# A change to a kernel

A Trainium2 kernel in raw Bass. Each change is traced through the code before it is run; then its result is given, and at the end why.

## The inputs

The reference program's inputs, by name, type and shape:

~~~text
x: float32 [6250, 128]
src: int32 [100000]
dst: int32 [100000]
edge_attr_64: float32 [100000, 64]
edge_weight: float32 [100000]
L1_gnn_ln_g: float32 [128]
L1_gnn_ln_b: float32 [128]
L1_gnn_W_l: float32 [128, 128]
L1_gnn_b_l: float32 [128]
L1_gnn_W_r: float32 [128, 128]
L1_gnn_b_r: float32 [128]
L1_gnn_att: float32 [8, 16]
L1_gnn_bias: float32 [128]
L2_gnn_W1: float32 [320, 128]
L2_gnn_b1: float32 [128]
L2_gnn_W2: float32 [128, 128]
L2_gnn_b2: float32 [128]
L2_gnn_Wn: float32 [128, 128]
L2_gnn_bn: float32 [128]
L2_gnn_gamma: float32 [128]
L2_gnn_beta: float32 [128]
L3_gnn_w_self: float32 [128, 128]
L3_gnn_b_self: float32 [128]
L3_gnn_w_neigh: float32 [128, 128]
L3_gnn_b_neigh: float32 [128]
L3_gnn_w_id: float32 [128, 128]
L3_gnn_b_id: float32 [128]
L3_gnn_a_low: float32 [128, 1]
L3_gnn_ab_low: float32 [1]
L3_gnn_a_high: float32 [128, 1]
L3_gnn_ab_high: float32 [1]
L3_gnn_a_id: float32 [128, 1]
L3_gnn_ab_id: float32 [1]
~~~

## The kernel

This version passes the check below. Parts that the changes do not touch are left out, as marked.

~~~python
from contextlib import ExitStack
import concourse.bass as bass
from concourse import mybir
F32 = mybir.dt.float32
I32 = mybir.dt.int32
U32 = mybir.dt.uint32
BF16 = mybir.dt.bfloat16
ALU = mybir.AluOpType
ACT = mybir.ActivationFunctionType
AX_X = mybir.AxisListType.X
NODES, EDGES, D, REL, HEADS = 6250, 100000, 128, 64, 8
P = 128
# ... lines 13 to 20 left out
TP = NT // CH
NB = -(-NODES // P)
NPAD = NB * P
BT = 7
NBAT = NB // BT
# ... lines 26 to 34 left out
EPS = 1e-5
SLOT, WEIGHT, FIRST, HI, LO = range(5)
assert NT * P >= EDGES and NB % BT == 0 and NT % CH == 0 and QB % RING == 0 and ZROW < PROWS
def gnn_program(nc, x, src_e, dst_t, prev_t, next_t, dst_e, last_row, weight_e, rel_t,
                ln_g, ln_b, W_l, b_l, W_r, b_r, att, bias,
# ... lines 40 to 42 left out
    with ExitStack() as ctx:
        def sb(name, shape, dt=F32):
            return ctx.enter_context(nc.sbuf_tensor(name, shape, dt))
        def sem(name):
            return ctx.enter_context(nc.semaphore(name))
# ... lines 48 to 83 left out
        biasg_b, b2_b, gamma_b, beta_b = (sb(n, [P, D]) for n in ("biasg_b", "b2_b", "gamma_b", "beta_b"))
# ... lines 85 to 103 left out
        slope = sb("slope", [P, 2, QE])
        hid = sb("hid", [P, 2, QE])
        alpha_s = sb("alpha_s", [P, 2, TQ * HEADS])
        fwd = sb("fwd", [TQ * HEADS, P])
        seg_max = sb("seg_max", [TQ * HEADS, 2, P])
        shifted = sb("shifted", [P, 2, TQ * HEADS])
        ex = sb("ex", [P, 2, TQ * HEADS])
        msg = sb("msg", [P, 2, TQ, ROWW])
        part_s = sb("part_s", [P, 2, TQ, ROWW])
        cmax = work[0:HEADS, 0:3 * NT].rearrange("p (k t) -> p k t", k=3)
        cexp = sb("cexp", [TP, 4, CH, HEADS])
        nidx = sb("nidx", [P, BT], I32)
        xidx = sb("xidx", [P, BT], I32)
        agg = sb("agg", [P, BT, ROWW])
        y7, x7, h7 = (sb(n, [P, BT, D]) for n in ("y7", "x7", "h7"))
        ht7, nt7 = sb("ht7", [P, BT, D]), sb("nt7", [P, BT, D])
        out7 = sb("out7", [P, BT, 2 * D])
        tails = agg[0:TP]
        heads = out7[0:TP].rearrange("p b f -> p (b f)")[:, 0:CH * ROWW].rearrange("p (c f) -> p c f", f=ROWW)
        own = work[:, 0:NB * D].rearrange("p (j f) -> p j f", f=D)
        mix = work[:, NB * D:NB * D + BT * 2 * D].rearrange("p (b f) -> p b f", f=2 * D)
# ... lines 125 to 134 stand in the diff
        htot = sb("htot", [NB, 2])
        def tview(k, dt=F32):
            v = work[0:TP, k * CH * P:(k + 1) * CH * P]
            return (v if dt == F32 else v.bitcast(dt)).rearrange("p (c e) -> p c e", e=P)
        dti, dpi, dni = tview(0, I32), tview(1, I32), tview(2, I32)
        dtf, dpf, dnf = tview(3), tview(4), tview(5)
        chg, loc, lastf = tview(6), tview(7), tview(8)
        lrank, slotf, sloti = tview(9), tview(10), tview(11, I32)
        zeros = sb("zeros", [P, ROWW])
        def nview(buf, parts=P, dt=F32):
            v = buf[0:parts].rearrange("p b f -> p (b f)")
            return v if dt == F32 else v.bitcast(dt)
        dst_ei, wcol = nview(y7, dt=I32)[:, 0:NT], nview(x7)[:, 0:NT]
        lrow_i, lrow = nview(h7, TP, I32)[:, 0:NT], nview(ht7, TP)[:, 0:NT]
        hilo_i = nview(out7, dt=I32)[:, 0:2 * NT].rearrange("p (k t) -> p k t", k=2)
        lrank_b = nview(nt7, TP, BF16)[:, 0:CH * P].rearrange("p (c e) -> p c e", e=P)
        tsm = sb("tsm", [TP, 12, CH])
        rank0_s = sb("rank0_s", [TP, CH], I32)
        tail0_i = sb("tail0_i", [TP, 2, CH], I32)
        xr0_i = sb("xr0_i", [NB, P], I32)
        bank = [ctx.enter_context(nc.psum_tensor(f"bank{i}", [P, 512], F32)) for i in range(8)]
# ... lines 156 to 159 left out
        tables_in, src_in, x_in, weights_in = (sem(n) for n in ("tables_in", "src_in", "x_in", "weights_in"))
        consts_made, zeros_made, zeroed = sem("consts_made"), sem("zeros_made"), sem("zeroed")
        prep_pe, prep_dve, rows_ready, rows_saved, rank0_in = (
            sem(n) for n in ("prep_pe", "prep_dve", "rows_ready", "rows_saved", "rank0_in"))
        pool_step = sem("pool_step")
        gathered = [sem(f"gathered{s}") for s in range(RING)]
        src_idx_ready = sem("src_idx_ready")
        partial_done, partial_copied = sem("partial_done"), sem("partial_copied")
        partial_stored = [sem(f"partial_stored{r}") for r in range(2)]
        onehot_ready = sem("onehot_ready")
        hist_ready, hist_done, hist_pe, hist_dve = (sem(n) for n in ("hist_ready", "hist_done", "hist_pe", "hist_dve"))
        loaded = {l: [sem(f"loaded{l}_{s}") for s in range(RING)] for l in (1, 2)}
        expanded = {l: sem(f"expanded{l}") for l in (1, 2)}
        onehot_t_ready = {l: sem(f"onehot_t_ready{l}") for l in (1, 2)}
        slope_ready, leaky_ready, alpha_done, alpha_copied, alpha_t_done, scan_done, max_t_done = (
            sem(n) for n in ("slope_ready", "leaky_ready", "alpha_done", "alpha_copied", "alpha_t_done",
                             "scan_done", "max_t_done"))
        shift_ready, ex_ready, weighted = (sem(n) for n in ("shift_ready", "ex_ready", "weighted"))
        hidden_ready, hidden_used, messages_ready = (sem(n) for n in ("hidden_ready", "hidden_used", "messages_ready"))
        tails_in, last_tails_in, heads_in, chain_pe, chain_dve, chain_act, chain_out = (
            sem(n) for n in ("tails_in", "last_tails_in", "heads_in", "chain_pe", "chain_dve", "chain_act", "chain_out"))
        node_idx_ready, node_rows = sem("node_idx_ready"), sem("node_rows")
        var_ready, std_ready = sem("var_ready"), sem("std_ready")
        norm_ready, xt_done, xt_copied, z_done, node_out = (
            sem(n) for n in ("norm_ready", "xt_done", "xt_copied", "z_done", "node_out"))
# ... lines 185 to 191 stand in the diff
        def uses(n, q, ring):
            return (QB // ring) * n + q // ring
        def sweep(eng, stages, span=1, beside=None):
            most = max(lead for _, lead in stages)
            for i in range(-most, 0):
                for stage, lead in stages:
                    if i + lead >= 0:
                        stage(0, i + lead)
            turns = NIT // span
            with eng.Fori(0, turns - 1) as m:
                for q in range(span * QB):
                    for stage, lead in stages:
                        stage(m * span, q + lead)
                    if beside is not None:
                        beside(m, q)
            for q in range(span * QB):
                for stage, lead in stages:
                    if q + lead < span * QB:
                        stage(NIT - span, q + lead)
                if beside is not None:
                    beside(turns - 1, q)
# ... lines 213 to 215 left out
        def states(b):
            return xa[:, bass.ds(b * BT, BT), :]
# ... lines 218 to 226 left out
        def _(sp):
# ... lines 228 to 234 left out
            loads = [
# ... lines 236 to 239 left out
                (biasg_b[:], bcast(bias, P)), (b2_b[:], bcast(b2, P)), (gamma_b[:], bcast(gamma, P)), (beta_b[:], bcast(beta, P)),
# ... lines 241 to 248 left out
            for to, of in loads:
                sp.dma_start(to, of).then_inc(weights_in, 16)
# ... lines 251 to 258 left out
            for k, of in ((0, loc), (1, lastf)):
                for c in range(CH):
                    sp.dma_start(pen_d[c * TP * HEADS:(c + 1) * TP * HEADS, k * P:(k + 1) * P].rearrange(
                        "(p h) e -> p h e", h=HEADS), of[:, c, :].unsqueeze(1).broadcast_to([TP, HEADS, P])
# ... lines 263 to 268 left out
            for to in (xr_d, b_d):
                sp.dma_start(to[0:XROWS, :].rearrange("(p r) f -> p r f", p=P),
                             zeros[:, 0:D].unsqueeze(1).broadcast_to([P, XROWS // P, D])).then_inc(zeroed, 16)
            sp.wait_ge(rows_saved, 16 * (2 + 2 * CH))
            def store_node_rows(to, layer):
                with sp.Fori(0, NBAT) as b:
                    sp.wait_ge(node_out, NBAT * layer + b + 2)
                    sp.dma_start(to[bass.ds(b * (BT * P), BT * P), :].rearrange("(j k) f -> k j f", k=P),
                                 out7[:, :, 0:D]).then_inc(rows_stored, 16)
            def load_windows(l, by_rank):
                def stage(n, q):
                    i, s = n * QB + q, q % RING
                    sp.wait_ge(expanded[l], i + 1)
                    _, first = nc.values_load_multi_w_load_instructions(
                        rank0[0:1, bass.ds(i * TQ, TQ)], engines=[mybir.EngineType.SP], min_val=0, max_val=NPAD,
                        skip_runtime_bounds_check_because="a rank is below the number of nodes")
                    for t in range(TQ):
                        sp.dma_start(win[:, s * TQ + t, :], by_rank[bass.ds(first[t], P), :]).then_inc(loaded[l][s], 16)
# ... lines 287 to 293 left out
            with sp.Fori(0, NBAT) as b:
                sp.wait_ge(state_ready, b + 1)
                sp.dma_start(x3_d[bass.ds(b * (BT * P), BT * P), :].rearrange("(j k) f -> k j f", k=P),
                             x7[:]).then_inc(state_stored, 16)
            with sp.Fori(0, NBAT) as b:
                sp.wait_ge(out_ready, b + 1)
                sp.dma_start(out[bass.ds(b * (BT * P), BT * P), :].rearrange("(j k) f -> k j f", k=P),
                             x7[:]).then_inc(out_stored, 16)
            sp.wait_ge(out_stored, 16 + 16 * NBAT)
            sp.wait_ge(rows_stored, 16 + 32 * NBAT)
            sp.wait_ge(state_stored, 16 + 16 * NBAT)
# ... lines 305 to 307 left out
        def _(pool):
# ... lines 309 to 334 left out
            def gather_quads(l, table):
                with pool.Fori(0, NIT) as n:
# ... lines 337 to 345 left out
            def chain(l):
                w = part_d[l].shape[1]
                early = (CH - 1) * TP
                def rows_in(buf, idx, c, of, done):
                    pool.indirect_dma_start(buf[:, c, 0:w], None, of,
                                            bass.IndirectOffsetOnAxis(idx[:, c:c + 1].bitcast(U32), 0)).then_inc(done, 16)
# ... lines 352 to 379 left out
            def rank_rows_out(l, to, b):
                pool.wait_ge(node_out, NBAT * l + b + 2)
                pool.sem_inc(pool_step, 1)
                for r in range(BT):
                    pool.indirect_dma_start(to, bass.IndirectOffsetOnAxis(xidx[:, r:r + 1].bitcast(U32), 0),
                                            out7[:, r, D:2 * D], None).then_inc(rank_scattered, 16)
            for l, table in enumerate((x, xl_d, a_d, x3_d)):
                if l in (1, 2):
                    pool.wait_ge(rows_stored, 16 + 16 * NBAT * l)
                if l == 3:
                    pool.wait_ge(state_stored, 16 + 16 * NBAT)
                gather_quads(l, table)
                chain(l)
                if l < 2:
# ... lines 394 to 396 left out
                    with pool.Fori(0, NBAT - 2) as b:
# ... lines 398 to 401 left out
                else:
                    with pool.Fori(0, NBAT) as b:
                        node_rows_in(l, b)
        OWN_BANKS = (2, 3, 5, 7)
        @block.tensor
        def _(pe):
            def mm(to, lhsT, rhs, start=True, stop=True):
                return nc.tensor.matmul(to, lhsT, rhs, start=start, stop=stop, skip_group_check=True)
            def flip(to, src, stop=True):
                k = src.shape[0]
                return nc.tensor.matmul(to, src, ident[0:k, 0:k], start=True, stop=stop, is_transpose=True,
# ... lines 413 to 432 left out
            def sum_partials(l, rhs_of, rhs_ready):
                def stage(n, q):
# ... lines 435 to 437 left out
                    if rhs_ready is None:
# ... lines 439 to 448 left out
            def count(n, q):
# ... lines 450 to 459 left out
            def chain_sums(l):
                w, per = (D + HEADS, 3) if l == 1 else (D, 4)
                for c2 in range(CH):
                    if l != 1:
                        tails_ready(l, c2)
                    to = bank[c2 // per][0:TP, (c2 % per) * w:(c2 % per + 1) * w]
                    for c in range(c2 + 1):
                        last = mm(to, chain_m[:, c2 * (c2 + 1) // 2 + c, :], tails[:, c, 0:w],
# ... lines 468 to 474 left out
            def project(layer, w_cat, bias_row, width, per, wait_rows, src):
                with pe.Fori(0, NBAT) as b:
                    done = NBAT * layer + b
                    wait_rows(b)
                    pe.wait_ge(xt_copied, done + 1)
                    to_columns(src, D, 0).then_inc(xt_done, 1)
                    pe.wait_ge(xt_copied, done + 2)
                    if layer < 2:
                        pe.wait_ge(node_out, done + 1)
                    else:
                        pe.wait_ge(u_read, b + 1)
                    for r in range(BT):
                        to = bank[2 + r // per][:, (r % per) * width:(r % per + 1) * width]
                        last = mm(to, ht7[:, r, :], w_cat, stop=bias_row is None)
                        if bias_row is not None:
                            last = mm(to, ones_b[:], bias_row, start=False)
                    last.then_inc(z_done, 1)
            sweep(pe, [(sum_partials(0, gathered_rhs, None), 0), (count, 0)])
# ... lines 493 to 502 left out
            project(0, w_lr[:], b_lr_parts, 2 * D, 2, lambda b: pe.wait_ge(norm_ready, b + 1), h7)
            def expand_gat(n, q):
# ... lines 505 to 509 left out
                for t in range(TQ):
                    to = bank[r][:, t * P:(t + 1) * P]
                    flip(to, g[:, s * TQ + t, :], stop=False)
                    last = mm(to, win[:, s * TQ + t, :], onehot_t[:, r, t * P:(t + 1) * P], start=False)
# ... lines 514 to 545 left out
            project(1, w_ab[:], None, 2 * D, 2, lambda b: pe.wait_ge(norm_ready, NBAT + b + 1), h7)
            def expand_mlp(n, q):
# ... lines 548 to 552 left out
                for t in range(TQ):
                    to = bank[r][:, t * P:(t + 1) * P]
                    flip(to, g[:, s * TQ + t, :], stop=False)
                    mm(to, w1c[:], rel[:, s, t * P:(t + 1) * P], start=False, stop=False)
                    last = mm(to, win[:, s * TQ + t, :], onehot_t[:, r, t * P:(t + 1) * P], start=False)
# ... lines 558 to 569 left out
            def own_projections(b, q):
                if q == STEP_FLIP:
                    pe.wait_ge(norm_ready, 2 * NBAT + b + 1)
                    pe.wait_ge(xt_copied, 3 * NBAT + b + 1)
                    to_columns(x7, D, 0).then_inc(xt_done, 1)
                if q == STEP_PROJECT:
                    pe.wait_ge(xt_copied, 3 * NBAT + b + 2)
                    for r in range(BT):
                        to = bank[OWN_BANKS[r // 2]][:, (r % 2) * 2 * D:(r % 2 + 1) * 2 * D]
                        mm(to, ht7[:, r, :], w_x[:], stop=False)
                        last = mm(to, ones[0:1, :], b_x[:], start=False)
# ... lines 581 to 583 left out
            with pe.Fori(0, NBAT) as b:
                pe.wait_ge(norm_ready, 3 * NBAT + b + 1)
                pe.wait_ge(xt_copied, 4 * NBAT + b + 1)
                to_columns(h7, D, 0).then_inc(xt_done, 1)
                pe.wait_ge(xt_copied, 4 * NBAT + b + 2)
                pe.wait_ge(mix_copied, b + 1)
                for r in range(BT):
                    to = bank[4 + r // 2][:, (r % 2) * 2 * D:(r % 2 + 1) * 2 * D]
                    mm(to, ht7[:, r, :], w_n[:], stop=False)
                    for k in range(2):
                        mm(to[:, k * D:(k + 1) * D], ident[:], own[:, bass.ds(b * BT + r, 1), :].rearrange("p o f -> p (o f)"),
                           start=False, stop=False)
                    last = mm(to, ones_b[:], b_n_parts, start=False)
                last.then_inc(mix_done, 1)
        @block.scalar
        def _(act):
# ... lines 600 to 604 left out
            for s in (xt_copied, node_out, applied):
                act.sem_inc(s, 1)
            for s in partial_stored + [rows_stored, state_stored, out_stored]:
# ... lines 608 to 627 left out
                    act.dma_start(part_d[l][bass.ds(i * QE, QE), :].rearrange("(t s) f -> s t f", s=P),
                                  part_s[:, r, :, 0:w]).then_inc(partial_stored[r], 16)
                return stage
            def refill(used, ahead):
                def stage(n, q):
                    i, s = n * QB + q, q % RING
                    act.wait_ge(used, i + 1 + ahead)
                    nc.scalar.copy(srcq[:, s * TQ:(s + 1) * TQ],
                                   srct[:, bass.ds(i * TQ + RING * TQ, TQ)]).then_inc(src_idx_ready, 1)
                return stage
            def load_columns(l):
                def stage(n, q):
                    i, s = n * QB + q, q % RING
                    act.wait_ge(expanded[l], i + 1)
                    if l == 1:
                        act.wait_ge(scan_done, i + 1)
                    act.dma_start(lrb[:, s, :], bcast(lrank_d[bass.ds(i * TQ, TQ), :].rearrange("t e -> (t e)"), P)
                                  ).then_inc(loaded[l][s], 16)
                    if l == 1:
                        act.dma_start(pen[:, s, :, :].rearrange("p k e -> p (k e)"),
                                      pen_d[bass.ds(i * TQ * HEADS, TQ * HEADS), :]).then_inc(loaded[l][s], 16)
# ... lines 649 to 657 stand in the diff
                if layer < 3:
                    act.wait_ge(z_done, done + 1)
                nc.scalar.copy(ht7[:, 0:4, :], bank[0][:, :].rearrange("p (r n) -> p r n", n=P))
                return nc.scalar.copy(ht7[:, 4:BT, :], bank[1][:, 0:3 * P].rearrange("p (r n) -> p r n", n=P))
            def rows_out(layer, b):
                done = NBAT * layer + b
                act.wait_ge(z_done, done + 2)
                act.wait_ge(rows_stored, 16 + 16 * done)
                if not (isinstance(done, int) and done == 0):
                    act.wait_ge(rank_scattered, 16 * BT * done)
                for k in range(4):
                    c = 2 if k < 3 else 1
                    nc.scalar.copy(out7[:, 2 * k:2 * k + c, :],
                                   bank[2 + k][:, 0:c * 2 * D].rearrange("p (r f) -> p r f", f=2 * D))
                nc.scalar.copy(xidx[:], node_xr[:, bass.ds(b * BT, BT)]).then_inc(node_out, 1)
            def project_out(layer, roots):
                def batch_roots(b):
                    for k in range(roots):
                        root((0, 2 * NBAT)[layer] + roots * b + k)
                def step(b):
                    batch_roots(b + 1)
                    rows_out(layer, b)
                    columns_out(layer, b + 1).then_inc(xt_copied, 1)
                batch_roots(0)
                columns_out(layer, 0).then_inc(xt_copied, 1)
                step(0)
                with act.Fori(1, NBAT - 1) as b:
# ... lines 685 to 696 left out
                i, r = n * QB + q, q % 2
                act.wait_ge(alpha_done, i + 3)
                act.wait_ge(shift_ready, i + 1)
                nc.scalar.copy(alpha_s[:, r, :], bank[2][:, 0:TQ * HEADS]).then_inc(alpha_copied, 1)
            def exponentials(n, q):
                i, r = n * QB + q, q % 2
                act.wait_ge(shift_ready, i + 3)
                act.wait_ge(weighted, i + 1)
                nc.scalar.activation(ex[:, r, :], shifted[:, r, :], ACT.Exp).then_inc(ex_ready, 1)
            sweep(act, [(slopes, 4), (copy_scores, 3), (put_partials(1), 0), (refill(weighted, 2), 1),
                        (load_columns(1), RING + 1), (exponentials, 2)])
            act.wait_ge(chain_dve, 4)
            nc.scalar.activation(cexp[:, 0], cexp[:, 0], ACT.Exp)
            nc.scalar.activation(cexp[:, 1], cexp[:, 1], ACT.Exp)
            nc.scalar.activation(cexp[:, 2], cexp[:, 2], ACT.Exp).then_inc(chain_act, 1)
            project_out(1, 1)
            def hidden(n, q):
                i, r = n * QB + q, q % 2
                act.wait_ge(expanded[2], i + 1 + RING)
                act.wait_ge(hidden_used, i + 1)
                nc.scalar.activation(hid[:, r, :], bank[r][:, :], ACT.Relu, bias=b1c[:, 0:1]).then_inc(hidden_ready, 1)
# ... lines 718 to 741 stand in the diff
                if k == 0:
                    nc.scalar.activation(z[:, 2, :], z[:, 1, :], ACT.Sqrt).then_inc(exp_ready, 1)
                else:
                    nc.scalar.activation(z[:, 2, :], z[:, 1, :], ACT.Exp, scale=(1.0, -1.0)[k - 1]).then_inc(exp_ready, 1)
            def own_columns(b, q):
                if q == STEP_COLUMNS:
                    columns_out(3, b).then_inc(xt_copied, 1)
                if q == STEP_SPLIT:
                    act.wait_ge(z_done, 3 * NBAT + b + 2)
                    act.wait_ge(mix_read, b + 1)
                    for k in range(4):
                        c = 2 if k < 3 else 1
                        z = bank[OWN_BANKS[k]][:, 0:c * 2 * D].rearrange("p (r f) -> p r f", f=2 * D)
                        nc.scalar.copy(own[:, bass.ds(b * BT + 2 * k, c), :], z[:, :, 0:D])
                        nc.scalar.activation(y7[:, 2 * k:2 * k + c, :], z[:, :, D:], ACT.Relu)
                    act.drain()
                    nc.scalar.activation(h7[:], y7[:], ACT.Square).then_inc(split_ready, 1)
                for k, at in enumerate((STEP_ROOT, STEP_EXP, STEP_EXP2)):
                    if q == at:
                        gate(z_id, k, 3 * b + k)
            sweep(act, [(refill(partial_done, 3 * NQ + 2), 0), (put_partials(3), 0)], 2, own_columns)
            def mix_rows(b):
                act.wait_ge(mix_done, b + 1)
                act.wait_ge(mix_read, NBAT + b + 1)
                for k in range(4):
                    c = 2 if k < 3 else 1
                    last = nc.scalar.activation(mix[:, 2 * k:2 * k + c, :],
                                                bank[4 + k][:, 0:c * 2 * D].rearrange("p (r f) -> p r f", f=2 * D), ACT.Relu)
                last.then_inc(mix_copied, 1)
            def squares(b):
                act.drain()
                nc.scalar.activation(mix_sq[:], mix, ACT.Square).then_inc(square_ready, 1)
            def gates(b):
# ... lines 775 to 790 stand in the diff
                mix_step(b)
            mix_step(NBAT - 1)
            root(5 * NBAT + NBAT - 1)
            results(NBAT - 1)
        @block.vector
        def _(dve):
            v = nc.vector
            dve.sem_inc(leaky_ready, 2)
            dve.sem_inc(scan_done, RING)
            for s in (shift_ready, weighted, messages_ready):
                dve.sem_inc(s, 2)
            for s in (u_read, mix_read):
                dve.sem_inc(s, 1)
            v.memset(zeros[:], 0.0).then_inc(zeros_made, 1)
            dve.wait_ge(consts_made, 1)
            v.tensor_copy(iota_row[:], iota_i[:])
            v.tensor_copy(iota_col[:], iota_ci[:])
            dve.wait_ge(tables_in, 16 * 6)
            v.tensor_copy(dtf, dti)
            v.tensor_copy(dpf, dpi)
            v.tensor_copy(dnf, dni)
# ... lines 812 to 836 left out
            v.tensor_tensor(tsm[:, 4, :], tsm[:, 3, :], bank[4][0:TP, CH:2 * CH], ALU.subtract)
# ... lines 838 to 859 left out
            v.scalar_tensor_tensor(out=tsm[:, 6, :], in0=tsm[:, 5, :], scalar=float(P), in1=tsm[:, 9, :],
                                   op0=ALU.add, op1=ALU.subtract)
# ... lines 862 to 885 left out
                    last.then_inc(onehot_ready, 1)
                return stage
            def hist_one_hots(n, q):
                i, r = n * QB + q, q % 2
                dve.wait_ge(hist_done, i + 1)
                for t in range(TQ):
                    v.tensor_scalar(hi1[:, r, t, :], iota_row[:, 0:NB], crec[:, r, t, HI:HI + 1], None, ALU.is_equal)
                    last = v.tensor_scalar(lo1[:, r, t, :], iota_row[:], crec[:, r, t, LO:LO + 1], None, ALU.is_equal)
                last.then_inc(hist_ready, 1)
            def transposed_one_hots(l, per_quad):
                def stage(n, q):
                    i, r, s = n * QB + q, q % 2, q % RING
                    dve.wait_ge(loaded[l][s], 16 * per_quad * (uses(n, q, RING) + 1))
                    dve.wait_ge(expanded[l], i + 1 + RING - 2)
                    v.tensor_scalar(onehot_t[:, r, :], lrb[:, s, :], iota_col[:, 0:1], None,
                                    ALU.is_equal).then_inc(onehot_t_ready[l], 1)
                return stage
            def chain_out_of_psum(l):
                for k in range(2):
                    dve.wait_ge(chain_pe, {0: 1, 2: 6, 3: 8}[l] + k)
# ... lines 906 to 939 stand in the diff
            def bc7(v2):
                return v2.unsqueeze(1).broadcast_to([P, BT, D])
            sweep(dve, [(one_hots(0), 0), (hist_one_hots, 0)])
            dve.wait_ge(weights_in, 16 * N_WEIGHTS)
            v.tensor_copy(lnb3[:], lnb[:, 0:1].broadcast_to([P, 3])).then_inc(prep_dve, 1)
            for c2 in range(CH):
                for c in range(c2 + 1):
                    v.tensor_scalar(chain_m[:, c2 * (c2 + 1) // 2 + c, :], lrow[:, c2 * TP:(c2 + 1) * TP],
                                    dtf[:, c, P - 1:P], None, ALU.is_equal)
            dve.drain()
            for c in range(CH):
                k = c * (c + 1) // 2 + c
                v.tensor_tensor(chain_m[:, k, :], chain_m[:, k, :], trieq[0:TP, 0:TP], ALU.mult)
            v.memset(penc[:], -BIG)
            dve.drain()
            v.tensor_tensor(penc[:, 0, 1:], lrow[0:HEADS, 1:], lrow[0:HEADS, 0:NT - 1], ALU.not_equal)
            v.tensor_tensor(penc[:, 1, 0:NT - 1], lrow[0:HEADS, 1:], lrow[0:HEADS, 0:NT - 1], ALU.not_equal)
            dve.drain()
            v.tensor_scalar(penc[:, 0, 1:], penc[:, 0, 1:], -BIG, None, ALU.mult)
            v.tensor_scalar(penc[:, 1, 0:NT - 1], penc[:, 1, 0:NT - 1], -BIG, None, ALU.mult)
# ... lines 960 to 975 left out
            v.scalar_tensor_tensor(out=hist[:, 3, :], in0=hist[:, 3, :], scalar=htot[:, 1:2], in1=hist[:, 1, :],
                                   op0=ALU.add, op1=ALU.subtract)
# ... lines 978 to 986 left out
            v.tensor_tensor(hist[:, 6, :], hist[:, 3, :], hist[:, 4, :], ALU.subtract)
# ... lines 988 to 992 left out
            v.reciprocal(hist[:, 7, :], hist[:, 7, :])
# ... lines 994 to 1016 left out
            high, rest, middle = (nview(buf, 3)[:, 0:5 * D] for buf in (x7, h7, y7))
            for part, of in ((high, biases[:]), (middle, rest)):
                v.tensor_copy(bias_parts[0:3], of)
# ... lines 1020 to 1022 left out
                v.tensor_tensor(rest, of, part, ALU.subtract)
# ... lines 1024 to 1034 left out
            with dve.Fori(0, NBAT) as b:
                dve.wait_ge(node_rows, 16 * BT * (b + 1))
                v.tensor_tensor(y7[:], agg[:, :, 0:D], states(b), ALU.add)
                dve.drain()
                next_indices(b)
                layer_norm(x7, y7, 2 * b)
                v.tensor_copy(states(b), x7[:])
                dve.wait_ge(xt_done, b + 1)
                layer_norm(h7, x7, 2 * b + 1)
# ... lines 1044 to 1058 left out
            def shift(n, q):
# ... lines 1060 to 1068 left out
                v.tensor_tensor(shifted[:, r, :], alpha_s[:, r, :], top, ALU.subtract).then_inc(shift_ready, 1)
# ... lines 1070 to 1092 left out
            v.tensor_tensor(cexp[:, 0], tail_m, top, ALU.subtract)
            v.tensor_tensor(cexp[:, 3], head_m, top, ALU.max)
            dve.drain()
            v.tensor_tensor(cexp[:, 1], top, cexp[:, 3], ALU.subtract)
            v.tensor_tensor(cexp[:, 2], head_m, cexp[:, 3], ALU.subtract)
# ... lines 1098 to 1120 left out
            with dve.Fori(0, NBAT) as b:
# ... lines 1122 to 1124 left out
                v.reciprocal(rden[:], rden[:])
                dve.drain()
                v.tensor_tensor(y7[:].rearrange("p b (h c) -> p b h c", c=HC),
# ... lines 1128 to 1131 left out
                v.tensor_tensor(y7[:], y7[:], bc7(biasg_b[:]), ALU.add)
                dve.drain()
                v.tensor_scalar(y7[:], y7[:], 0.0, None, ALU.max)
                dve.drain()
                v.scalar_tensor_tensor(out=y7[:], in0=states(b), scalar=2.0, in1=y7[:], op0=ALU.mult, op1=ALU.add)
                dve.drain()
                dve.wait_ge(xt_done, NBAT + b + 1)
                layer_norm(h7, y7, 2 * NBAT + b)
                v.tensor_copy(states(b), h7[:])
                dve.drain()
                dve.sem_inc(norm_ready, 1)
            v.memset(rel[REL:P, :, :], 0.0).then_inc(rel_cleared, 1)
            def messages(n, q):
                i, r = n * QB + q, q % 2
                dve.wait_ge(hidden_used, i + 3)
                dve.wait_ge(partial_done, 2 * NQ + i + 1)
                to = msg[:, r, :, 0:D]
                v.tensor_tensor(to, bank[2 + r][:, :].rearrange("p (t f) -> p t f", f=D),
                                b2_b[:].unsqueeze(1).broadcast_to([P, TQ, D]), ALU.add)
                dve.drain()
                v.tensor_scalar(to, to, 0.0, None, ALU.max).then_inc(messages_ready, 1)
# ... lines 1153 to 1160 stand in the diff
                        out=y7[:, 4 * k:4 * k + c, :], in0=bank[2 + k][:, 0:c * D].rearrange("p (r f) -> p r f", f=D),
                        scalar=0.0, in1=xa[:, bass.ds(b * BT + 4 * k, c), :], op0=ALU.max, op1=ALU.add)
# ... lines 1163 to 1191 stand in the diff
                dve.sem_inc(exp_wanted, 1)
            def score(z, k, count):
                ab = ab_b[:, 2:3] if k == 1 else ab_b[:, 0:2]
                dve.wait_ge(exp_ready, count + 1)
                v.reciprocal(z[:, 3, :], z[:, 2, :])
                dve.drain()
                v.tensor_tensor(z[:, 3, :], z[:, 3, :], z[:, 1, :], ALU.mult)
                dve.drain()
                v.tensor_tensor(z[:, 3, :], z[:, 3, :], z[:, 2, :], ALU.add)
                dve.drain()
                v.tensor_scalar(z[:, 3, :], z[:, 3, :], 0.5, 1e-16, ALU.mult, ALU.add)
                dve.drain()
                v.reciprocal(z[:, 3, :], z[:, 3, :])
                dve.drain()
                v.tensor_tensor(z[:, 0, :], z[:, 0, :], z[:, 3, :], ALU.mult)
                dve.drain()
                v.tensor_tensor(z[:, 0, :].rearrange("p (b k) -> p b k", k=k), z[:, 0, :].rearrange("p (b k) -> p b k", k=k),
                                ab.unsqueeze(1).broadcast_to([P, BT, k]), ALU.add)
                dve.drain()
                v.tensor_scalar(z[:, 1, :], z[:, 0, :], 0.0, None, ALU.min)
                v.tensor_scalar(z[:, 4, :], z[:, 0, :], 0.0, -5.0, ALU.max, ALU.add)
                dve.drain()
                dve.sem_inc(exp_wanted, 1)
            def elu(z, count):
                dve.wait_ge(exp_ready, count + 2)
# ... lines 1217 to 1220 left out
            def sigmoid(z, count):
                dve.wait_ge(exp_ready, count + 3)
                v.tensor_scalar(z[:, 3, :], z[:, 2, :], 1.0, None, ALU.add)
                dve.drain()
                v.reciprocal(z[:, 3, :], z[:, 3, :])
# ... lines 1226 to 1228 left out
            def own_gate(b, q):
                if q == STEP_STATES:
                    dve.wait_ge(xt_done, 3 * NBAT + b + 1)
                    v.tensor_copy(x7[:], states(b)).then_inc(norm_ready, 1)
                if q == STEP_DOTS:
                    dve.wait_ge(split_ready, b + 1)
                    v.tensor_tensor(nt7[:], y7[:], bc7(a_b[:, 2 * D:]), ALU.mult)
                    v.tensor_reduce(z_id[:, 1, :], h7[:], AX_X, ALU.add)
                    dve.drain()
                    v.tensor_reduce(z_id[:, 0, :], nt7[:], AX_X, ALU.add)
# ... lines 1239 to 1243 left out
                if q == STEP_MIX:
                    sigmoid(z_id, 3 * b)
                    v.tensor_tensor(y7[:], y7[:], z_id[:, 3, :].unsqueeze(2).broadcast_to([P, BT, D]), ALU.mult)
                    dve.drain()
                    v.tensor_tensor(states(b), states(b), y7[:], ALU.add)
                    dve.drain()
                    dve.sem_inc(mix_read, 1)
            dve.wait_ge(state_stored, 16 + 16 * NBAT)
            sweep(dve, [(one_hots(3), 0)], 2, own_gate)
            chain_out_of_psum(3)
            def neighbours(b):
                dve.wait_ge(node_rows, 16 * BT * (3 * NBAT + b + 1))
                dve.wait_ge(xt_done, 4 * NBAT + b + 1)
                v.tensor_tensor(h7[:], agg[:, :, 0:D],
                                rdeg[:, bass.ds(b * BT, BT)].unsqueeze(2).broadcast_to([P, BT, D]), ALU.mult)
                dve.drain()
                dve.sem_inc(norm_ready, 1)
                next_indices(b)
            parts = "p b (k f) -> p (b k) f"
            def dots(b):
                dve.wait_ge(mix_copied, b + 2)
                v.tensor_tensor(mix_a, mix, a_b[:, 0:2 * D].unsqueeze(1).broadcast_to([P, BT, 2 * D]), ALU.mult)
                dve.drain()
                v.tensor_reduce(z_mix[:, 0, :], mix_a.rearrange(parts, k=2), AX_X, ALU.add)
            def gates(b):
                count = 3 * NBAT + 3 * b
                dve.wait_ge(square_ready, b + 1)
                v.tensor_reduce(z_mix[:, 1, :], mix_sq[:].rearrange(parts, k=2), AX_X, ALU.add)
                dve.drain()
                squared_norm(z_mix)
                score(z_mix, 2, count)
                elu(z_mix, count)
                sigmoid(z_mix, count)
                v.tensor_tensor(mix_a.rearrange(parts, k=2), mix.rearrange(parts, k=2),
                                z_mix[:, 3, :].unsqueeze(2).broadcast_to([P, BT * 2, D]), ALU.mult)
                dve.drain()
                dve.sem_inc(mix_read, 1)
                v.tensor_tensor(y7[:], mix_a[:, :, 0:D], mix_a[:, :, D:], ALU.add)
                dve.drain()
                v.tensor_tensor(y7[:], y7[:], states(b), ALU.add)
                dve.drain()
                norm_stats(y7)
            neighbours(0)
            neighbours(1)
            dots(0)
            gates(0)
            with dve.Fori(1, NBAT - 1) as b:
                neighbours(b + 1)
                dots(b)
                norm_shift(5 * NBAT + b - 1)
                gates(b)
            dots(NBAT - 1)
            norm_shift(5 * NBAT + NBAT - 2)
            gates(NBAT - 1)
            norm_shift(5 * NBAT + NBAT - 1)
def kernel(**inputs):
    import numpy as np
    import concourse.bacc as bacc
    from concourse.bass_utils import run_bass_kernel_spmd
    def flat(name, count, fill):
        a = np.asarray(inputs[name])
        return np.concatenate([a, np.full((count - a.shape[0],) + a.shape[1:], fill, a.dtype)])
    dst = flat("dst", EPAD, NODES)
    edge = np.asarray([NODES + 1], dst.dtype)
# ... lines 1308 to 1333 left out
~~~

## The check

Each version is built for the chip and then run in the instruction-level simulator with its race detector on. The run must end, and the outputs must be finite and agree with the reference within bounds. A version can fail by a data race, a semaphore race, a deadlock, NaN or inf, wrong values, a read of memory that it has not written, or a refusal by the build. The simulator fills memory that was never written with NaN and refuses most reads of bytes that still belong to an earlier tile.

## Change 1, to the kernel above

~~~diff
--- before.py
+++ after.py
@@ -125,10 +125,10 @@
         mix_a = work[:, NB * D + BT * 2 * D:NB * D + 2 * BT * 2 * D].rearrange("p (b f) -> p b f", f=2 * D)
         mix_sq = out7
         bst = sb("bst", [P, BT, 6])
-        mv = sb("mv", [P, BT, 2])
-        var, std, rstd, nwt = (sb(n, [P, BT]) for n in ("var", "std", "rstd", "nwt"))
+        mv = sb("mv", [P, 2, BT, 2])
+        var, std, rstd, nshift = (sb(n, [P, 2, BT]) for n in ("var", "std", "rstd", "nshift"))
+        nwt = sb("nwt", [P, BT])
         rden = sb("rden", [P, BT, HEADS])
-        nshift = sb("nshift", [P, BT])
         z_id, z_mix = sb("z_id", [P, 5, BT]), sb("z_mix", [P, 5, BT * 2])
         hist = sb("hist", [NB, 8, P])
         histi = sb("histi", [NB, 2, P], I32)
@@ -185,7 +185,7 @@
         u_read, rel_cleared = sem("u_read"), sem("rel_cleared")
         rows_stored, rank_scattered = sem("rows_stored"), sem("rank_scattered")
         state_ready, state_stored = sem("state_ready"), sem("state_stored")
-        scale_ready, applied, split_ready = sem("scale_ready"), sem("applied"), sem("split_ready")
+        scale_ready, centred, applied, split_ready = (sem(n) for n in ("scale_ready", "centred", "applied", "split_ready"))
         mix_done, mix_copied, square_ready, mix_read, exp_wanted, exp_ready = (
             sem(n) for n in ("mix_done", "mix_copied", "square_ready", "mix_read", "exp_wanted", "exp_ready"))
         out_ready, out_stored = sem("out_ready"), sem("out_stored")
@@ -649,9 +649,9 @@
                     else:
                         act.dma_start(rel[0:REL, s, :], rel_t[:, bass.ds(i * QE, QE)]).then_inc(loaded[l][s], 16)
                 return stage
-            def root(count):
+            def root(count, k=0):
                 act.wait_ge(var_ready, count + 1)
-                nc.scalar.activation(std[:], var[:], ACT.Sqrt).then_inc(std_ready, 1)
+                nc.scalar.activation(std[:, k], var[:, k], ACT.Sqrt).then_inc(std_ready, 1)
             def columns_out(layer, b):
                 done = NBAT * layer + b
                 act.wait_ge(xt_done, done + 2)
@@ -718,24 +718,36 @@
             act.wait_ge(rel_cleared, 1)
             sweep(act, [(put_partials(2), 0), (load_columns(2), RING + 1), (hidden, 2),
                         (refill(expanded[2], RING), 2)])
-            def apply_norm(of, count, stored):
+            def apply_norm(of, to, k, count, done, free=None):
                 act.wait_ge(scale_ready, count + 1)
-                act.wait_ge(stored[0], stored[1])
+                if free is not None:
+                    act.wait_ge(free[0], free[1])
                 for r in range(BT):
-                    last = nc.scalar.activation(x7[:, r, :], of[:, r, :], ACT.Identity, bias=nshift[:, r:r + 1],
-                                                scale=rstd[:, r:r + 1])
-                return last
+                    last = nc.scalar.activation(to[:, r, :], of[:, r, :], ACT.Identity, bias=nshift[:, k, r:r + 1],
+                                                scale=rstd[:, k, r:r + 1])
+                last.then_inc(done, 1)
+            def inner_norm(b):
+                apply_norm(y7, nt7, 0, 0 if isinstance(b, int) and b == 0 else 2 * b - 1, centred)
             def new_states(b):
-                root(3 * NBAT + 2 * b + 1)
-                apply_norm(h7, b, (state_stored, 16 + 16 * b)).then_inc(applied, 1)
+                apply_norm(h7, x7, 1, 2 * NBAT - 1 if isinstance(b, int) and b == NBAT - 1 else 2 * b + 2, applied,
+                           (state_stored, 16 + 16 * b))
                 act.drain()
                 nc.scalar.copy(states(b), x7[:]).then_inc(state_ready, 1)
             columns_out(2, 0).then_inc(xt_copied, 1)
-            with act.Fori(0, NBAT - 1) as b:
-                root(3 * NBAT + 2 * b)
+            root(3 * NBAT)
+            columns_out(2, 1).then_inc(xt_copied, 1)
+            inner_norm(0)
+            with act.Fori(1, NBAT - 1) as b:
+                root(3 * NBAT + 2 * b - 1)
+                inner_norm(b)
                 columns_out(2, b + 1).then_inc(xt_copied, 1)
-                new_states(b)
-            root(3 * NBAT + 2 * (NBAT - 1))
+                root(3 * NBAT + 2 * b, 1)
+                new_states(b - 1)
+            root(3 * NBAT + 2 * (NBAT - 1) - 1)
+            inner_norm(NBAT - 1)
+            root(3 * NBAT + 2 * (NBAT - 1), 1)
+            new_states(NBAT - 2)
+            root(3 * NBAT + 2 * NBAT - 1, 1)
             new_states(NBAT - 1)
             def gate(z, k, count):
                 act.wait_ge(exp_wanted, count + 1)
@@ -775,16 +787,18 @@
                 for k in range(3):
                     gate(z_mix, k, 3 * NBAT + 3 * b + k)
             def results(b):
-                apply_norm(y7, NBAT + b, (out_stored, 16 + 16 * b)).then_inc(out_ready, 1)
+                apply_norm(y7, x7, 0, 2 * NBAT + b, out_ready, (out_stored, 16 + 16 * b))
             def mix_step(b):
                 mix_rows(b)
                 if not (isinstance(b, int) and b == NBAT - 1):
                     columns_out(4, b + 1).then_inc(xt_copied, 1)
+                first = isinstance(b, int) and b == 0
+                if not first:
+                    root(5 * NBAT + b - 1)
                 squares(b)
-                if not (isinstance(b, int) and b == 0):
-                    root(5 * NBAT + b - 1)
+                gates(b)
+                if not first:
                     results(b - 1)
-                gates(b)
             columns_out(4, 0).then_inc(xt_copied, 1)
             mix_step(0)
             with act.Fori(1, NBAT - 1) as b:
@@ -906,34 +920,36 @@
                     c0, c1 = 4 * k, min(CH, 4 * k + 4)
                     v.tensor_copy(heads[:, c0:c1, 0:D],
                                   bank[k][0:TP, 0:(c1 - c0) * D].rearrange("p (c f) -> p c f", f=D)).then_inc(chain_dve, 1)
-            def norm_stats(of):
+            def norm_stats(of, k=0):
                 for r in range(BT):
                     v.bn_stats(bst[:, r, :], of[:, r, :])
                 dve.drain()
                 for r in range(BT):
-                    v.bn_aggr(mv[:, r, :], bst[:, r, :])
-                dve.drain()
-                v.tensor_scalar(var[:], mv[:, :, 1], EPS, None, ALU.add).then_inc(var_ready, 1)
-            def norm_scale(count):
+                    v.bn_aggr(mv[:, k, r, :], bst[:, r, :])
+                dve.drain()
+                v.tensor_scalar(var[:, k], mv[:, k, :, 1], EPS, None, ALU.add).then_inc(var_ready, 1)
+            def norm_scale(count, k=0):
+                r1 = rstd[:, k]
                 dve.wait_ge(std_ready, count + 1)
-                v.reciprocal(rstd[:], std[:])
-                dve.drain()
-                v.scalar_tensor_tensor(out=nwt[:], in0=rstd[:], scalar=-0.5, in1=rstd[:], op0=ALU.mult, op1=ALU.mult)
-                dve.drain()
-                v.tensor_tensor(nwt[:], nwt[:], var[:], ALU.mult)
-                dve.drain()
-                v.scalar_tensor_tensor(out=rstd[:], in0=nwt[:], scalar=1.5, in1=rstd[:], op0=ALU.add, op1=ALU.mult)
-                dve.drain()
-            def norm_shift(count):
-                norm_scale(count)
-                v.scalar_tensor_tensor(out=nshift[:], in0=mv[:, :, 0], scalar=-1.0, in1=rstd[:], op0=ALU.mult, op1=ALU.mult)
+                v.reciprocal(r1, std[:, k])
+                dve.drain()
+                v.scalar_tensor_tensor(out=nwt[:], in0=r1, scalar=-0.5, in1=r1, op0=ALU.mult, op1=ALU.mult)
+                dve.drain()
+                v.tensor_tensor(nwt[:], nwt[:], var[:, k], ALU.mult)
+                dve.drain()
+                v.scalar_tensor_tensor(out=r1, in0=nwt[:], scalar=1.5, in1=r1, op0=ALU.add, op1=ALU.mult)
+                dve.drain()
+            def norm_shift(count, k=0):
+                norm_scale(count, k)
+                v.scalar_tensor_tensor(out=nshift[:, k], in0=mv[:, k, :, 0], scalar=-1.0, in1=rstd[:, k],
+                                       op0=ALU.mult, op1=ALU.mult)
                 dve.drain()
                 dve.sem_inc(scale_ready, 1)
             def layer_norm(to, of, count):
                 norm_stats(of)
                 norm_scale(count)
                 for r in range(BT):
-                    v.tensor_scalar(to[:, r, :], of[:, r, :], mv[:, r, 0:1], rstd[:, r:r + 1], ALU.subtract, ALU.mult)
+                    v.tensor_scalar(to[:, r, :], of[:, r, :], mv[:, 0, r, 0:1], rstd[:, 0, r:r + 1], ALU.subtract, ALU.mult)
                 dve.drain()
             def next_indices(b):
                 v.tensor_copy(nidx[:], node_row[:, bass.ds(b * BT + BT, BT)]).then_inc(node_idx_ready, 1)
@@ -1153,8 +1169,9 @@
             sweep(dve, [(messages, 1), (transposed_one_hots(2, TQ + 2), 3), (one_hots(2), 2)])
             chain_out_of_psum(2)
             def updated(b):
-                v.tensor_tensor(nt7[:], states(b), bc7(beta_b[:]), ALU.add)
                 dve.wait_ge(z_done, 2 * NBAT + b + 2)
+                if not (isinstance(b, int) and b == 0):
+                    dve.wait_ge(centred, b)
                 for k in range(2):
                     c = (4, 3)[k]
                     last = v.scalar_tensor_tensor(
@@ -1163,29 +1180,33 @@
                 last.then_inc(u_read, 1)
                 dve.drain()
                 norm_stats(y7)
-                norm_scale(3 * NBAT + 2 * b)
-                for r in range(BT):
-                    v.scalar_tensor_tensor(out=y7[:, r, :], in0=y7[:, r, :], scalar=mv[:, r, 0:1], in1=gamma_b[:],
-                                           op0=ALU.subtract, op1=ALU.mult)
-                dve.drain()
-                dve.wait_ge(applied, b + 1)
-                for r in range(BT):
-                    v.scalar_tensor_tensor(out=h7[:, r, :], in0=y7[:, r, :], scalar=rstd[:, r:r + 1], in1=nt7[:, r, :],
-                                           op0=ALU.mult, op1=ALU.add)
-                dve.drain()
             def summed(b):
                 dve.wait_ge(xt_done, 2 * NBAT + b + 2)
                 next_indices(b)
-            def normalised(b):
-                norm_stats(h7)
-                norm_shift(3 * NBAT + 2 * b + 1)
+            def scaled(b):
+                dve.wait_ge(centred, b + 1)
+                dve.wait_ge(applied, b + 1)
+                v.tensor_tensor(h7[:], nt7[:], bc7(gamma_b[:]), ALU.mult)
+                dve.drain()
+            def residual(b):
+                v.tensor_tensor(h7[:], h7[:], bc7(beta_b[:]), ALU.add)
+                dve.drain()
+                v.tensor_tensor(h7[:], h7[:], states(b), ALU.add)
+                dve.drain()
+                norm_stats(h7, 1)
             summed(0)
-            with dve.Fori(0, NBAT - 1) as b:
+            updated(0)
+            norm_shift(3 * NBAT)
+            with dve.Fori(1, NBAT) as b:
+                summed(b)
                 updated(b)
-                summed(b + 1)
-                normalised(b)
-            updated(NBAT - 1)
-            normalised(NBAT - 1)
+                scaled(b - 1)
+                norm_shift(3 * NBAT + 2 * b - 1)
+                residual(b - 1)
+                norm_shift(3 * NBAT + 2 * b, 1)
+            scaled(NBAT - 1)
+            residual(NBAT - 1)
+            norm_shift(3 * NBAT + 2 * NBAT - 1, 1)
             def squared_norm(z):
                 v.tensor_scalar(z[:, 1, :], z[:, 1, :], 1e-34, None, ALU.max)
                 dve.drain()
~~~

### Trace

1. Hunks in order.
 - Buffers: `mv`, `var`, `std`, `rstd`, `nshift` gain a two-slot axis; `nwt` stays single. Growth is about 200 bytes per partition.
 - Semaphores: `centred` is added, starting at 0.
 - Scalar `root`: takes slot `k`.
 - Scalar layer 2: `apply_norm` takes target, slot, count and done semaphore. `inner_norm` writes `nt7` from `y7`; `new_states` writes `x7` from `h7`. The loop is skewed by one batch.
 - Scalar final phase: `results` counts from `2 * NBAT`. In `mix_step`, `root` moves before `squares`, and `results(b - 1)` moves behind `gates(b)`.
 - Vector helpers: `norm_stats`, `norm_scale`, `norm_shift` take `k`; `layer_norm` uses slot 0.
 - Vector layer 2: `updated` loses its normalisation and gains a `centred` wait; `scaled` and `residual` are new; the loop runs `Fori(1, NBAT)`.

2. Constants. NB = 49, so NBAT = 7. The upper bound of `Fori` is exclusive: `Fori(1, NBAT - 1)` is followed by `mix_step(NBAT - 1)`. The new Vector loop therefore runs b = 1..6, and the new Scalar loop b = 1..5.

3. Do the var/std counts agree? Vector order from index 21: `updated(0)` gives 21; at trip b `updated(b)` gives 21+2b-1 and `residual(b-1)` gives 21+2b; `residual(6)` gives 34. Trip 1: 22, 23. Trip 6: 32, 33. Scalar roots: 21; trip 1: 22 and 23 (slot 1); trip 5: 30, 31; the tail 32, 33, 34, with slots 0, 1, 1. Both lists match in order and slot, and the last phase starts at 35 = 5*NBAT, as `root(5 * NBAT + b - 1)` expects at b = 1.

4. Does `scale_ready` agree? `norm_shift` increments at index 0 (inner 0), 2b-1 (inner b), 2b (outer b-1) and 13 (outer 6). `inner_norm(b)` uses 0 or 2b-1. `new_states(b-1)` uses 2(b-1)+2 = 2b; `new_states(5)` uses 12; `new_states(6)` uses 13. That is 14 increments, and `results(b)` continues at 14+b. Consistent.

5. Can the skewed layer-2 loop deadlock? Trip b=1: `summed(1)` needs batch 1's flip. TensorE needs the first `xt_copied`, and batch 1's gather follows `next_indices` in `summed(0)`. `updated(1)` needs z_done for batch 1, which needs `columns_out(2, 1)` (issued before `inner_norm(0)`) and `u_read` from `updated(0)`. It then needs `centred >= 1`, from `inner_norm(0)`, whose `scale_ready >= 1` came from `norm_shift(21)`. `scaled(0)` needs `applied >= 1`, the initial increment. Trip 5: `applied >= 5` needs `new_states(3)`, issued in Scalar's trip 4. Tail: `scaled(6)` needs `applied >= 7`, from `new_states(5)`, which Scalar issues before root 34. `columns_out` still runs for batches 0..6. No cycle in the printed lines.

6. Is `y7` safe in layer 2? Scalar reads it in `inner_norm(b-1)`; Vector rewrites it in `updated(b)` behind `dve.wait_ge(centred, b)`, which is the b-th increment, attached to the last ACTIVATE. Ordered.

7. `nt7`: `inner_norm(b)` writes it after `scale_ready >= 2b`. The increment follows `scaled(b-1)` and its drain, the previous read. The read in `scaled(b)` waits `centred, b + 1`. `h7`: `scaled(b)` waits `applied, b + 1`, meaning `new_states(b-1)` has read it. Both hold.

8. Slots: `rstd` and `nshift` slot 0 are rewritten after the `centred` wait in `updated(b)`; slot 1 after `applied` in `scaled(b)`. `std` is rewritten only after the next `var_ready`, behind the drains of `norm_scale`. `states(b-1)` is read in `residual(b-1)` before Scalar overwrites it, because `new_states` waits for the later `norm_shift`. The second-slot operands are [P, BT] slices with [P, 1] columns in SBUF, legal for ACTIVATE scale and bias.

9. The moved `root` in the final phase: at b=1 it waits `var_ready` from Vector `gates(0)`, issued before `dots(1)`. `columns_out(4, 2)` ahead of it needs `neighbours(2)`, which Vector runs first in trip 1. `norm_shift(35)` after `dots(1)` finds its `std_ready`, and the Vector `gates(1)` finds `square_ready`. No cycle.

10. The moved `results`. Which access to `y7` does it now face? Scalar at b=1 issues `squares(1)`, three gates, then `results(0)`, that is `apply_norm(y7, x7, 0, 2 * NBAT + b, out_ready, ...)`: seven ACTIVATEs reading `y7[:, r, :]`. Vector's `gates(1)` runs `score`, `elu`, `sigmoid`; the last waits `exp_ready, count + 3`. It then writes `mix_a`, drains, does `dve.sem_inc(mix_read, 1)` and runs `v.tensor_tensor(y7[:], mix_a[:, :, 0:D], mix_a[:, :, D:], ALU.add)`.

11. Does anything hold that write until `results(0)` has read batch 0's `y7`? Before the change `results(b - 1)` stood ahead of `gates(b)` on Scalar, so the exponentials' `exp_ready` told Vector that the earlier reads were over; ScalarE's queue is strict FIFO. Now the third `exp_ready` increment belongs to an instruction ahead of `results(0)`, and says nothing of it. `out_ready` is waited on only by SP in the printed lines. `centred` and `applied` are not used by `apply_norm` here, and `mix_read` runs from Vector to Scalar. The `mix_copied` wait in `dots(2)` comes after Vector's write. So no printed wait orders the pair.

12. Could `results(0)` simply always finish first? It has its own `scale_ready` and `out_stored` waits and seven ACTIVATEs, while Vector has a sigmoid tail and one multiply between. The Trainium skill says the engines run in parallel and meet only through semaphores, so timing is no order. The second write, `y7` plus `states(b)`, is equally unordered. The fault recurs at b = 1..6.

13. Are the other inputs of `results` exposed? `rstd` and `nshift` slot 0 are next rewritten by `norm_shift(36)` after `dots(2)`, which waits `mix_copied, 4`. `mix_copied` must start at 1 for TensorE's first `mix_copied, b + 1`, so the value 4 comes from `mix_rows(2)`, behind `results(0)`. Ordered; only `y7` is open. Parts of `elu` and `sigmoid` are left out; both are shared or generic over z and a count, and their printed parts carry only the `exp_ready` wait.

14. Weighing: layer 2's counts, slots and buffers close. The final phase lost the order between Scalar's read of `y7` in `results(b - 1)` and Vector's write in `gates(b)`. The missing edge exists on every schedule, so the race detector should report it; wrong output values would be only a consequence. The forecast is a data race on `y7`, first met at b = 1.

Verdict before the run: it fails with a data race (chance of passing: 4 in 100).

### Result

The version failed with a data race.

~~~text
RaceCondition: Single-core race (core 0)
WRITE(y7) without proper synchronization with prior op READ(y7) which is Activation instruction #4501, but this WRITE is only synchronized with Activation instructions through #4500.
Prior Instruction I-10557 : ACT Activation wait:S[out_stored]>=R[Activation_tmp_10554] out=[dt.float32@x7_set:[[896, 128], [1, 128]]] in=[dt.float32@y7_set:[[896, 128], [1, 128]], dt.float32@nshift_set:[[14, 128], [1, 1]], dt.float32@rstd_set:[[14, 128], [1, 1]], 0] func=ActivationFunctionType.Identity 
Current Instruction I-14558 : DVE TensorTensor out=[dt.float32@y7_set:[[896, 128], [1, 896]]] in=[dt.float32@work_set+8064:[[10752, 128], [256, 7], [1, 128]], dt.float32@work_set+8192:[[10752, 128], [256, 7], [1, 128]]] op=AluOpType.add 
~~~

## Trying a fix

Step 11 found this fault: ACT #4501, I-10557, is the first `y7` read of `results(0)`, and DVE I-14558 is the `mix_a` sum in `gates(1)`, ordered only through #4500. Vector must wait for `out_ready` at `b`, leaving the moved `results` in place.

~~~diff
--- before.py
+++ after.py
@@ -1300,4 +1300,6 @@
                 dve.drain()
                 dve.sem_inc(mix_read, 1)
+                if not (isinstance(b, int) and b == 0):
+                    dve.wait_ge(out_ready, b)
                 v.tensor_tensor(y7[:], mix_a[:, :, 0:D], mix_a[:, :, D:], ALU.add)
                 dve.drain()
~~~

The b-th `out_ready` increment sits on the last ACTIVATE of `results(b - 1)`, so every read precedes the write. That call needs `norm_shift(5 * NBAT + b - 1)` and the three gates, all served before the new wait, so no cycle appears. The next increment needs a later `scale_ready`, hence follows the wait. The risk is a left-out line that starts `out_ready` above 0, unlikely given SP's count, or a hidden second fault. Chance of passing: 92 in 100.

The patched version passed the check.

The pass confirms that the `out_ready` wait orders the reads before the add; the patched version was not run on a chip. The patch cures the fault and keeps the moved `results`. It gives up overlap between that call's reads and Vector's first add. Putting `results(b - 1)` back ahead of `gates(b)` would also mend it, undoing the move. Batch numbers 0 and 1 are likely: the message shows a register.

## Why change 1 failed

The rule is the Trainium skill's: engines run in parallel unless a semaphore joins them, and unsynchronized access is a hazard. In the passing kernel `results(b - 1)` stood ahead of the gates, so the FIFO order of ScalarE made the same `exp_ready` cover the reads. After the change the third `exp_ready` increment comes ahead of the reads in `results(b - 1)` and does not cover them. A chip could therefore normalise batch b-1 from batch b's values; the version was not run there.

The trace in hindsight. The forecast of the trace was right. Steps 10 and 11 decided it and hold. Recounted and holding: `var_ready` indices 21 to 34, 14 `scale_ready` increments, `applied` at 5 and 7, and `mix_copied` at 4. Step 13's starting value of 1 for `mix_copied` is inferred from TensorE's first wait, and its account of `elu` and `sigmoid` leans on left-out lines; the message's limit settles that no unseen wait covers the read. The trip b = 1 is likely. Layer 2's skew, which the trace cleared, stays as it was in the patched version.

To carry over. When a reader is moved later on its own engine, find which later increments used to vouch for it on the other engine, and check that the next writer of its input buffer still waits, directly or through other waits, for the completion of the read itself or of something ordered after it.
